# A change to a kernel

A Trainium2 kernel in Tile. Each change is traced through the code before it is run; then its result is given, and at the end why.

## The inputs

From the reference program:

~~~python
kernel_name = 'mk_flamingo_gated_d4_seqx_r8_c030b7'
~~~

The reference program's inputs, by name, type and shape:

~~~text
x: float32 [4, 256, 256]
ctx_512: float32 [4, 256, 64]
g_xattn: float32 [4]
g_ffn: float32 [4]
L0_xattn_W_k: float32 [64, 64]
L0_xattn_b_k: float32 [64]
L0_xattn_ln_gamma: float32 [256]
L0_xattn_ln_beta: float32 [256]
L0_ffn_gate_w: float32 [256, 8]
L0_ffn_gate_b: float32 [8]
L0_ffn_expert_w: float32 [8, 256, 256]
L0_ffn_expert_b: float32 [8, 256]
L1_xattn_Wq: float32 [256, 256]
L1_xattn_Wkv_expand: float32 [512, 64]
L1_xattn_Wout: float32 [256, 256]
L1_ffn_w_gate: float32 [1024, 256]
L1_ffn_w_up: float32 [1024, 256]
L1_ffn_w_down: float32 [256, 1024]
L2_xattn_Wq: float32 [64, 64]
L2_xattn_Wk: float32 [64, 64]
L2_xattn_gamma_raw: float32 []
L2_ffn_w12: float32 [8, 256, 256]
L2_ffn_w3: float32 [8, 256, 128]
L2_ffn_router_w: float32 [8, 256]
L2_ffn_expert_bias: float32 [8]
L2_ffn_sw1: float32 [1024, 256]
L2_ffn_sw2: float32 [1024, 256]
L2_ffn_sw3: float32 [256, 1024]
L3_ffn_W_router: float32 [8, 256]
L3_ffn_W_sgate: float32 [1, 256]
L3_ffn_Ws_gate_up: float32 [256, 1408]
L3_ffn_Ws_down: float32 [704, 256]
L3_ffn_We_gate_up: float32 [8, 256, 352]
L3_ffn_We_down: float32 [8, 176, 256]
~~~

## The kernel

This version passes the check below. Parts that the changes do not touch are left out, as marked.

~~~python
from contextlib import ExitStack, contextmanager
import numpy as np
import concourse.bass as bass
import concourse.tile as tile
from concourse import mybir
from concourse._compat import with_exitstack
from concourse.masks import make_identity
F32 = mybir.dt.float32
BF16 = mybir.dt.bfloat16
U32 = mybir.dt.uint32
AF = mybir.ActivationFunctionType
ALU = mybir.AluOpType
AX = mybir.AxisListType
PSUM = bass.MemoryType.PSUM
P = 128
B, S, D, C = 4, 256, 256, 64
NT = B * S // P
HT = NT // 2
TH = HT * P
KC = D // P
E = 8
H1, D1 = 16, 16
# ... lines 23 to 29 left out
ROUND = 12582912.0
NEG = -1.0e30
LOWEST = -3.0e38
# ... lines 33 to 37 left out
CW_END = CW_K2 + C
CHUNKS2S = [P] * (SH2 // P)
CHUNKS3S = [min(P, SH3 - c) for c in range(0, SH3, P)]
NB = (2 * B * S + E * (P - 1)) // P
@with_exitstack
def flamingo(ctx: ExitStack, tc: tile.TileContext, a: dict, out: bass.AP):
    nc = tc.nc
    const = ctx.enter_context(tc.tile_pool(name="const", bufs=1))
    wpool = ctx.enter_context(tc.tile_pool(name="wpool", bufs=11))
    xtp = ctx.enter_context(tc.tile_pool(name="xtp", bufs=2))
    xnp = ctx.enter_context(tc.tile_pool(name="xnp", bufs=10))
    tmp = ctx.enter_context(tc.tile_pool(name="tmp", bufs=4))
    small = ctx.enter_context(tc.tile_pool(name="small", bufs=4))
    pools = {}
    @contextmanager
    def psum(stage, singles, doubles):
        with ExitStack() as both:
            for n, bufs in ((1, singles), (2, doubles)):
                if bufs:
                    pools[n] = both.enter_context(
                        tc.tile_pool(name=f"ps{n}_{stage}", bufs=bufs, space=PSUM, reuse_waits="tile")
                    )
            yield
    def bank(dtype=F32):
        return pools[1].tile([P, 512 if dtype == F32 else 1024], dtype, tag="b1", name="b1")
    def banks():
        return pools[2].tile([P, 2, 512], F32, tag="b2", name="b2")
    stage = ctx.enter_context(ExitStack())
    stage.enter_context(psum("l0", 4, 2))
    def sm(shape, name, dtype=F32):
        return small.tile([P, *shape], dtype, tag=name, name=name)
    def t512(name):
        return tmp.tile([P, 512], F32, tag="t512", name=name)
    turn = [0]
    def evac(dst, src):
        turn[0] ^= 1
        if turn[0]:
            nc.vector.tensor_copy(dst, src)
        else:
            nc.scalar.copy(dst, src)
    def weights(src, width):
        w = wpool.tile([P, 1024], F32, tag="w", name="w")
        nc.sync.dma_start(w[:, :width], src)
        return w
    x = []
    xv = a["x"].rearrange("b (t p) d -> (b t) p d", p=P)
    for t in range(NT):
        xt = const.tile([P, D], F32, tag=f"x{t}", name=f"x{t}")
        nc.sync.dma_start(xt, xv[t])
        x.append(xt)
    ctxA = const.tile([C + 1, B * S], F32, tag="ctxA", name="ctxA")
    nc.sync.dma_start(ctxA, a["ctxA"])
    cw = const.tile([C + 1, CW_END], F32, tag="cw", name="cw")
    nc.sync.dma_start(cw, a["cw"])
    gates = const.tile([P, 2, 4], F32, tag="gates", name="gates")
    nc.sync.dma_start(gates[:, 0, :], a["g_xattn"].partition_broadcast(P))
    nc.sync.dma_start(gates[:, 1, :], a["g_ffn"].partition_broadcast(P))
    rows = const.tile([P, 2, D], F32, tag="rows", name="rows")
    nc.sync.dma_start(rows[:, 0, :], a["ln_gamma"].partition_broadcast(P))
    nc.sync.dma_start(rows[:, 1, :], a["ln_beta"].partition_broadcast(P))
    router = const.tile([P, KC, 3 * E + 1], F32, tag="router", name="router")
    nc.sync.dma_start(router, a["router"])
    rbias = const.tile([P, 2, E], F32, tag="rbias", name="rbias")
    nc.sync.dma_start(rbias[:, 0, :], a["gate_b"].partition_broadcast(P))
    nc.sync.dma_start(rbias[:, 1, :], a["expert_bias"].partition_broadcast(P))
    gam = const.tile([P, 1], F32, tag="gam", name="gam")
    nc.sync.dma_start(gam, a["gamma_raw"].partition_broadcast(P))
    had = const.tile([P, P], F32, tag="had", name="had")
    nc.sync.dma_start(had, a["hadamard"])
    ident = const.tile([P, P], F32, tag="ident", name="ident")
    make_identity(nc, ident)
    identb = const.tile([P, P], BF16, tag="identb", name="identb")
    nc.vector.tensor_copy(identb, ident)
    ones = const.tile([P, P], F32, tag="ones", name="ones")
    nc.gpsimd.memset(ones, 1.0)
    neghalf = const.tile([P, HT], F32, tag="neghalf", name="neghalf")
    nc.gpsimd.memset(neghalf, -0.5)
    iota = const.tile([P, E], F32, tag="iota", name="iota")
    nc.gpsimd.iota(iota, [[1, E]], base=0, channel_multiplier=0, allow_small_or_imprecise_dtypes=True)
    cmask = const.tile([P, 2, 3, P], BF16, tag="cmask", name="cmask")
# ... lines 118 to 127 left out
    zero = const.tile([P, D], F32, tag="zero", name="zero")
# ... lines 129 to 132 left out
    onesb = const.tile([P, P], BF16, tag="onesb", name="onesb")
    nc.gpsimd.memset(onesb, 1.0)
    before = const.tile([P, P], BF16, tag="before", name="before")
# ... lines 136 to 138 left out
    lower = const.tile([P, E, E], F32, tag="lower", name="lower")
# ... lines 140 to 144 left out
    block = const.tile([P, NB], F32, tag="block", name="block")
    nc.gpsimd.iota(block, [[1, NB]], base=0, channel_multiplier=0, allow_small_or_imprecise_dtypes=True)
    part = const.tile([P, 1], F32, tag="part", name="part")
    nc.gpsimd.iota(part, [[1, 1]], base=0, channel_multiplier=1, allow_small_or_imprecise_dtypes=True)
    def gate(kind, layer):
        return gates[:, kind, layer : layer + 1]
    def layernorm(h):
        mv = sm([HT, 2], "ln_mv")
        for i in range(HT):
            st = sm([6], "ln_st")
            nc.vector.bn_stats(st, x[h * HT + i])
            nc.vector.bn_aggr(mv[:, i, :], st)
        ve = sm([HT], "ln_ve")
        nc.vector.tensor_scalar_add(ve, mv[:, :, 1], 1e-5)
        rstd = sm([HT], "ln_rstd")
        nc.gpsimd.tensor_tensor(rstd, ve, neghalf, ALU.pow)
        tiles = []
        for i in range(HT):
            xn = xnp.tile([P, D], F32, tag="xn", name="xn")
            nc.vector.tensor_scalar(
                xn, x[h * HT + i], mv[:, i, 0:1], rstd[:, i : i + 1], ALU.subtract, ALU.mult
            )
            tiles.append(xn)
        return tiles
    def transposed(tiles):
        xt = xtp.tile([P, KC, TH], F32, tag="xnT", name="xnT")
        for kc in range(KC):
            pt = bank()
            for i, xn in enumerate(tiles):
                nc.tensor.transpose(pt[:, i * P : (i + 1) * P], xn[:, kc * P : (kc + 1) * P], ident)
            evac(xt[:, kc, :], pt)
        return xt
    def project(dst, lhs, rhs):
        for kc in range(KC):
            nc.tensor.matmul(dst, lhs(kc), rhs(kc), start=kc == 0, stop=kc == KC - 1)
    def route(xt, c0, n):
        pl = bank()[:, : HT * n].rearrange("p (t e) -> p t e", e=n)
        for i in range(HT):
            project(
                pl[:, i, :], lambda kc: xt[:, kc, i * P : (i + 1) * P], lambda kc: router[:, kc, c0 : c0 + n]
            )
        return pl
    def in_order():
        return tc.manual_schedule(engines={mybir.EngineType.PE})
    def top2(vals, hot):
        m8 = sm([HT, E], "top_m8")
        i8 = sm([HT, E], "top_i8", U32)
        for i in range(HT):
            nc.vector.max(out=m8[:, i, :], in_=vals[:, i, :])
            nc.vector.max_index(out=i8[:, i, :], in_max=m8[:, i, :], in_values=vals[:, i, :])
        at = sm([HT, 2], "top_at")
        nc.vector.tensor_copy(at, i8[:, :, 0:2])
        io = iota.unsqueeze(1).to_broadcast([P, HT, E])
        for n in range(2):
            nc.vector.tensor_tensor(hot[:, n], io, at[:, :, n : n + 1].to_broadcast([P, HT, E]), ALU.is_equal)
    class Dispatch:
        def __init__(self, name, pool, hot, combine):
            self.name, self.pool = name, pool
            mask = self.sm([NT + 1, E], "d_mask", BF16)
            nc.gpsimd.memset(mask[:, NT, :], 0.0)
            nc.vector.tensor_add(mask[:, :NT, :], hot[:, 0], hot[:, 1])
            pr = bank()[:, : (NT + 1) * E].rearrange("p (t e) -> p t e", e=E)
            for t in (NT, *range(NT)):
                r = (t + 1) % (NT + 1)
                nc.tensor.matmul(
                    pr[:, r:, :], onesb, mask[:, t : t + 1, :].to_broadcast([P, NT + 1 - r, E]),
                    start=t == NT, stop=False, skip_group_check=True,
                )
            nc.tensor.matmul(pr, before, mask, start=False, stop=True, skip_group_check=True)
            nb = self.sm([E], "d_nb")
            nc.vector.tensor_scalar(nb, pr[:, NT, :], 1.0 / P, 0.5 - 0.5 / P, ALU.mult, ALU.add)
            nc.vector.tensor_scalar_add(nb, nb, ROUND)
            nc.vector.tensor_scalar(nb, nb, ROUND, None, ALU.subtract)
            before_e = self.sm([E, E], "d_before")
            nc.vector.tensor_mul(before_e, lower, nb.unsqueeze(1).to_broadcast([P, E, E]))
            first = self.sm([E], "d_first")
            nc.vector.tensor_reduce(first, before_e, AX.X, ALU.add)
            end = self.sm([E], "d_end")
            nc.vector.tensor_add(end, first, nb)
            nc.vector.tensor_scalar_mul(first, first, float(P))
            place = self.sm([NT, E], "d_place")
            nc.vector.tensor_tensor(place, pr[:, :NT, :], first.unsqueeze(1).to_broadcast([P, NT, E]), ALU.add)
            pick = self.sm([2, NT, E], "d_pick")
            nc.vector.tensor_mul(pick, hot, place.unsqueeze(1).to_broadcast([P, 2, NT, E]))
            at = self.sm([2, NT], "d_at")
            nc.vector.tensor_reduce(at, pick, AX.X, ALU.add)
            self.at = self.sm([2, NT], "d_row", U32)
            nc.vector.tensor_copy(self.at, at)
            ended = self.sm([NB, E], "d_ended")
            nc.vector.tensor_tensor(
                ended, block.unsqueeze(2).to_broadcast([P, NB, E]), end.unsqueeze(1).to_broadcast([P, NB, E]),
                ALU.is_ge,
            )
            of = self.sm([NB], "d_expert")
            nc.vector.tensor_reduce(of, ended, AX.X, ALU.add)
            nc.vector.tensor_scalar(of, of, float(E - 1), float(P), ALU.min, ALU.mult)
            self.of = self.sm([NB], "d_of", U32)
            nc.vector.tensor_scalar(self.of, of, part, None, ALU.add)
            nc.vector.tensor_mul(pick, hot, combine.unsqueeze(1).to_broadcast([P, 2, NT, E]))
            self.coef = self.sm([2, NT], "d_coef")
            nc.vector.tensor_reduce(self.coef, pick, AX.X, ALU.add)
        def sm(self, shape, name, dtype=F32):
            return self.pool.tile([P, *shape], dtype, tag=name, name=name, bufs=1)
        def indices(self, ap):
            return bass.IndirectOffsetOnAxis(ap=ap, axis=0)
        def send(self, tiles):
            for t, xn in enumerate(tiles):
                for n in range(2):
                    sent = nc.gpsimd.indirect_dma_start(
                        out=rows_in, out_offset=self.indices(self.at[:, n, t : t + 1]), in_=xn, in_offset=None
                    )
                    if t + n:
                        tc.declare_no_dep(sent.ins, group=self.name, reason="all pairs have rows of their own")
                    tc.add_to_no_dep_group(self.name, sent.ins)
        def experts(self, src, ff, parts):
            hs = ff // parts
            state = {}
            def load(n):
                w = self.pool.tile([P, KC * 2 * ff + parts * D], F32, tag="d_w", name="d_w", bufs=6)
# ... lines 264 to 266 left out
                xb = self.pool.tile([P, D], F32, tag="d_x", name="d_x", bufs=6)
# ... lines 268 to 271 left out
                xbT = self.pool.tile([P, KC, P], F32, tag="d_xT", name="d_xT", bufs=3)
                evac(xbT.rearrange("p k t -> p (k t)"), pt)
                state[n] = w, xbT
            def up(n):
                w, xbT = state[n]
                pg = bank()[:, : 2 * ff]
                project(pg, lambda kc: xbT[:, kc, :], lambda kc: w[:, kc * 2 * ff : (kc + 1) * 2 * ff])
                hb = self.pool.tile([P, ff], F32, tag="d_h", name="d_h", bufs=3)
                nc.scalar.activation(hb, pg[:, :ff], AF.Silu)
                nc.vector.tensor_mul(hb, hb, pg[:, ff:])
                state[n] = w, hb
            def turn_round(n):
                w, hb = state[n]
                pt = bank()[:, : parts * P]
                for c in range(parts):
                    nc.tensor.transpose(pt[:hs, c * P : (c + 1) * P], hb[:, c * hs : (c + 1) * hs], ident)
                hbT = self.pool.tile([P, parts * P], F32, tag="d_hT", name="d_hT", bufs=3)
                evac(hbT[:hs], pt[:hs])
                state[n] = w, hbT
            def down(n):
                w, hbT = state.pop(n)
                po = bank()[:, :D]
                for c in range(parts):
                    c0 = KC * 2 * ff + c * D
                    nc.tensor.matmul(
                        po, hbT[:hs, c * P : (c + 1) * P], w[:hs, c0 : c0 + D], start=c == 0, stop=c == parts - 1
                    )
                y = self.pool.tile([P, D], F32, tag="d_y", name="d_y", bufs=4)
                evac(y, po)
                nc.sync.dma_start(rows_out[n * P : (n + 1) * P, :], y)
# ... lines 302 to 305 left out
        def collect(self):
            for t in range(NT):
                for n in range(2):
                    y = self.pool.tile([P, D], F32, tag="d_yt", name="d_yt", bufs=8)
                    nc.gpsimd.indirect_dma_start(
                        out=y, out_offset=None, in_=rows_out, in_offset=self.indices(self.at[:, n, t : t + 1])
                    )
                    add_scaled(t, y, self.coef[:, n, t : t + 1])
    def add_scaled(t, val, scale):
        nc.vector.scalar_tensor_tensor(x[t], val, scale, x[t], ALU.mult, ALU.add)
    def swiglu(dst, w, hs, xt):
        pg = banks()
        for side in range(2):
            project(
                pg[:hs, side, :],
                lambda kc: w[:, (side * KC + kc) * hs : (side * KC + kc + 1) * hs],
                lambda kc: xt[:, kc, :],
            )
        sil = t512("sil")
        nc.scalar.activation(sil[:hs, :], pg[:hs, 0, :], AF.Silu)
        nc.vector.tensor_mul(dst, pg[:hs, 1, :], sil[:hs, :])
    def shared_weights(name, sizes):
        return [(weights(a[name + "_s"][j, :, : 4 * hs + D], 4 * hs + D), hs) for j, hs in enumerate(sizes)]
    def shared_ffn(pool, ws, h, xt, scale):
        hT = pool.tile([P, len(ws), TH], F32, tag="hT", name="hT")
# ... lines 331 to 341 left out
    def moe_ffn(pool, name, sizes, router, scale, ff, parts, early):
        ws = shared_weights(name, sizes)
        hot = pool.tile([P, 2, NT, E], F32, tag="hot", name="hot", bufs=1)
        combine = pool.tile([P, NT, E], F32, tag="combine", name="combine", bufs=1)
# ... lines 346 to 367 left out
    with tc.tile_pool(name="l0a", bufs=1) as lp:
        kvT = lp.tile([C, B * S], F32, tag="kvT", name="kvT")
# ... lines 370 to 375 left out
        kvn = lp.tile([P, NT, C], F32, tag="kvn", name="kvn")
# ... lines 377 to 383 left out
        for h in range(2):
            xt = transposed(layernorm(h))
            sim = lp.tile([P, HT, S], F32, tag="sim", name="sim", bufs=2)
# ... lines 387 to 430 left out
    graph = const.tile([P, NT, S], F32, tag="graph", name="graph")
    def graph_rows(pool, qkT2, t, rows_of):
# ... lines 433 to 437 left out
        sim = pool.tile([P, S], F32, tag="g_sim", name="g_sim")
        sig = pool.tile([P, S], F32, tag="g_sig", name="g_sig")
        nc.vector.tensor_copy(sim, ps)
        nc.scalar.activation(sig, ps, AF.Sigmoid, scale=1.0 / 16.0)
        left = sim
        for k in range(0, TOPK2, 8):
            m8 = sm([8], "g_m8")
            nc.vector.max(out=m8, in_=left)
            if k + 8 < TOPK2:
                work = pool.tile([P, S], F32, tag="g_work", name="g_work")
# ... lines 448 to 453 left out
    def graph_batch(b, al):
        for it in range(2):
            pt = bank()[:, :S]
            for jt in range(2):
                nc.tensor.transpose(pt[:, jt * P : (jt + 1) * P], al[:, jt, it * P : (it + 1) * P], ident)
            nc.vector.tensor_add(graph[:, 2 * b + it, :], al[:, it, :], pt)
    with tc.tile_pool(name="l0f", bufs=2) as lp:
        eb = lp.tile([P, E * D], F32, tag="eb", name="eb", bufs=1)
        nc.sync.dma_start(eb, a["expert_b"].partition_broadcast(P))
        qkT2 = lp.tile([C, 2, B * S], F32, tag="qkT2", name="qkT2", bufs=1)
# ... lines 464 to 469 left out
        for h in range(2):
            xt = transposed(layernorm(h))
            pl = route(xt, 0, E)
            lg = sm([HT, E], "r_lg")
            nc.vector.tensor_add(lg, pl, rbias[:, 0:1, :].to_broadcast([P, HT, E]))
# ... lines 475 to 479 left out
            for i in range(HT):
                t = h * HT + i
                re = lp.tile([P, E, D], F32, tag="re", name="re")
                for j in range(E // 2):
                    pe = bank()
                    project(
                        pe, lambda kc: xt[:, kc, i * P : (i + 1) * P],
                        lambda kc: ws[j][:, kc * 2 * D : (kc + 1) * 2 * D],
                    )
                    be = t512("be0")
                    nc.vector.tensor_add(be, pe, eb[:, j * 2 * D : (j + 1) * 2 * D])
                    for e in (2 * j, 2 * j + 1):
                        nc.scalar.activation(
                            re[:, e, :], be[:, (e % 2) * D : (e % 2 + 1) * D], AF.Relu, scale=half[:, i, e : e + 1]
                        )
                for n in (4, 2, 1):
                    nc.gpsimd.tensor_add(re[:, :n, :], re[:, :n, :], re[:, n : 2 * n, :])
                add_scaled(t, re[:, 0, :], gate(1, 0))
                if t % 2 == 0:
                    al = lp.tile([P, 2, S], F32, tag="al", name="al")
# ... lines 500 to 502 left out
    with tc.tile_pool(name="l1", bufs=1) as l1:
        wq1 = [l1.tile([P, 2 * FF1], BF16, tag=f"wq1_{n}", name=f"wq1_{n}") for n in range(3)]
        mw = l1.tile([P, 3], F32, tag="mw", name="mw")
        rmw = l1.tile([P, 3], F32, tag="rmw", name="rmw")
        def ternary():
            part = sm([3, 2], "w_part")
            raw = [[weights(a[f"l1_w{n}"][j], FF1) for j in range(2)] for n in range(3)]
            for n in range(3):
                for j in range(2):
                    nc.vector.tensor_reduce(
                        part[:, n, j : j + 1], raw[n][j], AX.X, ALU.add, apply_absolute_value=True
                    )
            psum = bank()
            nc.tensor.matmul(psum[:, :6], ones, part.rearrange("p n j -> p (n j)"), start=True, stop=True)
            nc.vector.tensor_reduce(
                mw, psum[:, :6].rearrange("p (n j) -> p n j", j=2), AX.X, ALU.add
            )
            nc.vector.tensor_scalar(mw, mw, 1.0 / (FF1 * D), 1e-5, ALU.mult, ALU.max)
            nc.vector.reciprocal(rmw, mw)
            for n in range(3):
                for j in range(2):
                    w = raw[n][j]
                    nc.vector.tensor_scalar(w, w, rmw[:, n : n + 1], 1.0, ALU.mult, ALU.min)
                    nc.vector.tensor_scalar(w, w, -1.0, ROUND, ALU.max, ALU.add)
                    nc.vector.tensor_scalar(
                        wq1[n][:, j * FF1 : (j + 1) * FF1], w, ROUND, None, ALU.subtract
                    )
        stage.close()
        with tc.tile_pool(name="l1a", bufs=2) as lp, psum("l1a", 8, 0):
            wq = weights(a["l1_wq"], KC * 4 * P)
            wo = weights(a["l1_wo"], KC * D)
            kT = lp.tile([P, 4, B * S], F32, tag="kT1", name="kT1", bufs=1)
            for j in range(4):
                for h in range(2):
# ... lines 537 to 540 left out
                    )
                    evac(kT[:, j, h * TH : (h + 1) * TH], pk)
            vw = H1 * (D1 + 1)
            va = lp.tile([P, NT, H1, 32], F32, tag="va1", name="va1", bufs=1)
            nc.gpsimd.memset(va, 0.0)
            for t in range(NT):
                pk = bank()[:, :vw]
                nc.tensor.matmul(
                    pk, ctxA[:, t * P : (t + 1) * P], cw[:, CW_V1 : CW_V1 + vw], start=True, stop=True
                )
                evac(va[:, t, :, : D1 + 1], pk.rearrange("p (h d) -> p h d", d=D1 + 1))
            cms = []
            for n in range(2):
                cm = lp.tile([P, 2, 4, 4, 32], F32, tag=f"cm1_{n}", name=f"cm1_{n}", bufs=1)
                nc.gpsimd.memset(cm, 0.0)
                cms.append(cm)
            ternary()
            def group(n):
                return slice(32 * n, 32 * (n + 1))
            def masked(side):
                pn = [bank() for _ in range(4)]
                for n in range(4):
                    nc.tensor.matmul(
                        pn[n][:, : 3 * P].rearrange("p (a k) -> p a k", a=3)[:, 0::2, :], identb,
                        cmask[:, side, 0::2, :], start=True, stop=False,
                    )
                return pn
            def maxima(b):
                tok = slice((b % 2) * S, (b % 2 + 1) * S)
                qT = lp.tile([P, 4, S], F32, tag="qT1", name="qT1")
                for j in range(4):
                    pq = bank()[:, :S]
                    project(
                        pq, lambda kc: wq[:, kc * 512 + j * P : kc * 512 + (j + 1) * P], lambda kc: xt[:, kc, tok]
                    )
                    evac(qT[:, j, :], pq)
                m3 = lp.tile([P, 4, 4, 3], F32, tag="m31", name="m31")
                for j in range(4):
                    pn = masked(0)
                    for n in range(4):
                        nc.tensor.matmul(
                            pn[n][:, :P], qT[group(n), j, :P], kT[group(n), j, b * S : b * S + P],
                            start=False, stop=True,
                        )
                    for n in range(4):
                        nc.tensor.matmul(
                            pn[n][:, P : 3 * P], qT[group(n), j, P:], kT[group(n), j, b * S : (b + 1) * S],
                            start=False, stop=True, skip_group_check=True,
                        )
                    for n in range(4):
                        nc.vector.tensor_reduce(
                            m3[:, j, n, :], pn[n][:, : 3 * P].rearrange("p (a k) -> p a k", a=3), AX.X, ALU.max,
                            negate=True,
                        )
                    if j < 3:
                        yield None
                cm = cms[b % 2]
                nc.vector.tensor_copy(cm[:, 0, :, :, D1], m3[:, :, :, 0])
                nc.vector.tensor_tensor(cm[:, 1, :, :, D1], m3[:, :, :, 1], m3[:, :, :, 2], ALU.min)
                for qt in range(2):
                    pt = bank()
                    for j in range(4):
                        nc.tensor.transpose(
                            pt[:, j * P : (j + 1) * P], cm[:, qt, j].rearrange("p g c -> p (g c)"), ident
                        )
                    qv = qT[:, :, qt * P : (qt + 1) * P]
                    nc.vector.tensor_add(qv, qv, pt.rearrange("p (j q) -> p j q", j=4))
                yield qT
            def attended(b, qT):
                att = [lp.tile([P, H1, D1], F32, tag=f"att1_{qt}", name=f"att1_{qt}") for qt in range(2)]
                for j in range(4):
                    pn = masked(1)
                    for n in range(4):
                        nc.tensor.matmul(
                            pn[n][:, : 2 * P], kT[group(n), j, b * S : b * S + P], qT[group(n), j, :],
                            start=False, stop=True, skip_group_check=True,
                        )
                    for n in range(4):
                        nc.tensor.matmul(
                            pn[n][:, 2 * P : 3 * P], kT[group(n), j, b * S + P : (b + 1) * S], qT[group(n), j, P:],
                            start=False, stop=True,
                        )
                    pT = lp.tile([P, 4, 3 * P], F32, tag="pT1", name="pT1", bufs=3)
                    for n in range(4):
                        nc.scalar.activation(pT[:, n, :], pn[n][:, : 3 * P], AF.Exp, scale=0.25)
                    yield
                    if j % 2 == 0:
                        acc = bank().rearrange("p (j q) -> p j q", j=2)
                    for n in range(4):
                        nc.tensor.matmul(
                            acc[group(n), j % 2, :], va[:, 2 * b, 4 * j + n, :], pT[:, n, : 2 * P],
                            start=True, stop=False,
                        )
                    for n in range(4):
                        nc.tensor.matmul(
                            acc[group(n), j % 2, P:], va[:, 2 * b + 1, 4 * j + n, :], pT[:, n, 2 * P :],
                            start=False, stop=True,
                        )
                    if j % 2 == 0:
                        continue
                    oT = lp.tile([P, 2, S], F32, tag="oT1", name="oT1")
                    evac(oT, acc)
                    pt = bank()
                    for qt in range(2):
                        for jj in range(2):
                            c = (2 * qt + jj) * P
                            nc.tensor.transpose(pt[:, c : c + P], oT[:, jj, qt * P : (qt + 1) * P], ident)
                    ov = pt.rearrange("p (q h c) -> p q h c", q=2, h=8)
                    rec = sm([2, 8, 1], "a1_rec")
                    nc.vector.reciprocal(rec, ov[:, :, :, D1 : D1 + 1])
                    for qt in range(2):
                        nc.vector.tensor_mul(
                            att[qt][:, 4 * (j - 1) : 4 * (j + 1), :], ov[:, qt, :, :D1],
                            rec[:, qt].to_broadcast([P, 8, D1]),
                        )
                for qt in range(2):
                    attf = att[qt].rearrange("p h d -> p (h d)")
                    pt = bank()[:, :D]
                    for kc in range(KC):
                        nc.tensor.transpose(pt[:, kc * P : (kc + 1) * P], attf[:, kc * P : (kc + 1) * P], ident)
                    attT = lp.tile([P, D], F32, tag="attT1", name="attT1")
                    evac(attT, pt)
                    po = bank()[:, :D]
                    project(po, lambda kc: attT[:, kc * P : (kc + 1) * P], lambda kc: wo[:, kc * D : (kc + 1) * D])
                    add_scaled(2 * b + qt, po, gate(0, 1))
            behind = None
            for b in range(B + 1):
                if b < B and b % 2 == 0:
                    xt = transposed(layernorm(b // 2))
                ahead = maxima(b) if b < B else iter(())
                qT = None
                for _ in range(4):
                    qT = next(ahead, None)
                    if behind is not None:
                        next(behind)
                if behind is not None:
                    next(behind, None)
                behind = attended(b, qT) if b < B else None
        stage.enter_context(psum("l1f", 4, 2))
        with tc.tile_pool(name="l1f", bufs=2) as lp:
            gdn = l1.tile([P, 1], F32, tag="gdn", name="gdn")
            nc.vector.tensor_scalar(gdn, mw[:, 2:3], gate(1, 1), 1.0 / 128.0, ALU.mult, ALU.mult)
            def rounded(dst, src, scale, work):
                nc.vector.tensor_scalar(work, src, scale, ROUND, ALU.mult, ALU.add)
                nc.vector.tensor_scalar(dst, work, ROUND, 127.0, ALU.subtract, ALU.min)
            for h in range(2):
                tiles = layernorm(h)
                amax = sm([HT], "q_amax")
                for i in range(HT):
                    nc.vector.tensor_reduce(
                        amax[:, i : i + 1], tiles[i], AX.X, ALU.max, apply_absolute_value=True
                    )
                nc.vector.tensor_scalar_max(amax, amax, 1e-5)
# ... lines 694 to 700 left out
                for i in range(HT):
                    q = lp.tile([P, D], BF16, tag="xq", name="xq", bufs=4)
                    rounded(q, tiles[i], qs[:, i : i + 1], tiles[i])
                    xq.append(q)
                    diag = t512("diag")[:, :P]
                    nc.vector.tensor_scalar_mul(diag, ident, dq[:, i : i + 1])
                    nc.tensor.matmul(psb[:, i * P : (i + 1) * P], ones, diag, start=True, stop=True)
                sbc = t512("sbc")
                evac(sbc, psb)
                xqT = lp.tile([P, KC, TH], BF16, tag="xqT", name="xqT")
                for kc in range(KC):
                    pt = bank(BF16)
                    for i in range(HT):
                        nc.tensor.transpose(pt[:, i * P : (i + 1) * P], xq[i][:, kc * P : (kc + 1) * P], identb)
                    evac(xqT[:, kc, :], pt[:, :TH])
                z = lp.tile([P, FF1 // P, TH], F32, tag="z", name="z", bufs=3)
                for c in range(FF1 // P):
                    pg = banks()
                    for n in range(2):
                        project(
                            pg[:, n, :],
                            lambda kc: wq1[n][:, kc * FF1 + c * P : kc * FF1 + (c + 1) * P],
                            lambda kc: xqT[:, kc, :],
                        )
                    gs = t512("gs1")
                    nc.vector.tensor_mul(gs, pg[:, 0, :], sbc)
                    nc.scalar.activation(gs, gs, AF.Silu, scale=mw[:, 0:1])
                    nc.vector.tensor_mul(z[:, c, :], pg[:, 1, :], gs)
                for s in (1, 2, 4):
                    zn = lp.tile([P, FF1 // P, TH], F32, tag="z", name="z", bufs=3)
# ... lines 731 to 737 left out
                for i in range(HT):
# ... lines 739 to 744 left out
                    hm = sm([1], "q_hm")
                    nc.vector.tensor_reduce(hm, pf, AX.XY, ALU.max, apply_absolute_value=True)
                    nc.vector.tensor_scalar(hm, hm, cs[:, i : i + 1], 1e-5, ALU.mult, ALU.max)
                    hs = sm([1], "q_hs")
                    nc.vector.reciprocal(hs, hm)
                    nc.vector.tensor_scalar(hs, hs, cs[:, i : i + 1], 128.0, ALU.mult, ALU.mult)
                    work = lp.tile([P, FF1], F32, tag="hwork", name="hwork")
                    hq = lp.tile([P, FF1], BF16, tag="hq", name="hq")
# ... lines 753 to 756 left out
                    hqT = lp.tile([P, FF1], BF16, tag="hqT", name="hqT")
                    evac(hqT, pt)
                    po = bank()[:, :D]
                    for c in range(FF1 // P):
                        nc.tensor.matmul(
# ... lines 762 to 768 left out
    cg = const.tile([P, 2], F32, tag="cg", name="cg")
# ... lines 770 to 777 left out
    with tc.tile_pool(name="l2f", bufs=2) as lp:
        def router2(h, xt, hot, combine):
            nc.scalar.activation(combine, route(xt, E, E), AF.Sigmoid)
            sel = sm([HT, E], "r_lg")
            nc.vector.tensor_add(sel, combine, rbias[:, 1:2, :].to_broadcast([P, HT, E]))
            top2(sel, hot)
# ... lines 784 to 791 left out
    with tc.tile_pool(name="l3a", bufs=2) as lp, psum("l3a", 8, 0):
        kT = lp.tile([P, 2, B * S], F32, tag="kT3", name="kT3", bufs=1)
        nc.sync.dma_start(kT, a["l3_kT"])
        va = lp.tile([P, NT, KV3, 32], F32, tag="va3", name="va3", bufs=1)
        nc.sync.dma_start(va, a["l3_v"])
        pads = []
        for n in range(4):
            pad = lp.tile([P, 2, G3, 4, 32], F32, tag=f"pad3_{n}", name=f"pad3_{n}", bufs=1)
            nc.gpsimd.memset(pad, 0.0)
            pads.append(pad)
        def queries(qT, ah, qt, pad):
            pt = bank()
            for g in range(G3):
                nc.tensor.transpose(
                    pt[:, g * P : (g + 1) * P], pad[:, ah, g].rearrange("p k c -> p (k c)"), ident
                )
            evac(qT[:, ah, :, qt * P : (qt + 1) * P], pt.rearrange("p (g q) -> p g q", g=G3))
        def group(k):
            return slice(32 * k, 32 * (k + 1))
        class Maxima:
            def __init__(self, b):
                self.b = b
                self.units = [(ah, qt, g0) for ah in range(2) for qt in range(2) for g0 in (0, 2)]
                self.qT = lp.tile([P, 2, G3, S], F32, tag="qT3", name="qT3")
                self.qm = lp.tile([P, 2, G3, S], F32, tag="qm3", name="qm3")
                self.pads = pads[2 * (b % 2) : 2 * (b % 2) + 2]
                for qt, pad in enumerate(self.pads):
                    if b > 1:
                        nc.gpsimd.memset(pad[:, :, :, :, D3], 0.0)
                    for ah in range(2):
                        src = tiles[2 * (b % 2) + qt].rearrange("p (a k g d) -> p a g k d", a=2, k=4, g=G3)
                        nc.gpsimd.tensor_copy(pad[:, ah, :, :, :D3], src[:, ah])
                    for ah in range(2):
                        queries(self.qT, ah, qt, pad)
            def score(self, u, k, pn, half):
                ah, qt, g0 = self.units[u]
                nc.tensor.matmul(
                    pn[:, half * S : (half + 1) * S], self.qT[group(k), ah, g0 + half, qt * P : (qt + 1) * P],
                    kT[group(k), ah, self.b * S : (self.b + 1) * S], start=True, stop=True,
                )
            def reduce(self, u, k, pn):
                ah, qt, g0 = self.units[u]
                nc.vector.tensor_reduce(
                    self.pads[qt][:, ah, g0 : g0 + 2, k, D3], pn.rearrange("p (g s) -> p g s", g=2),
                    AX.X, ALU.max, negate=True,
                )
            def late(self, u):
                ah, qt, g0 = self.units[u]
                if g0:
                    queries(self.qm, ah, qt, self.pads[qt])
        class Sums:
            def __init__(self, b, qm):
                self.b, self.qm = b, qm
                self.units = [(ah, g0, kt) for ah in range(2) for g0 in (0, 2) for kt in range(2)]
                self.att = [lp.tile([P, H3, D3], F32, tag=f"att3_{qt}", name=f"att3_{qt}") for qt in range(2)]
                self.pT = {}
            def score(self, u, k, pn):
                ah, g0, kt = self.units[u]
                c = self.b * S + kt * P
                nc.tensor.matmul(
                    pn, kT[group(k), ah, c : c + P], self.qm[group(k), ah, g0 : g0 + 2, :], start=True, stop=True
                )
            def reduce(self, u, k, pn):
                if u not in self.pT:
                    self.pT[u] = lp.tile([P, 4, 2 * S], F32, tag="pT3", name="pT3", bufs=3)
                nc.scalar.activation(self.pT[u][:, k, :], pn, AF.Exp, scale=D3**-0.5)
            def sum(self, u):
                ah, g0, kt = self.units[u]
                if kt == 0:
                    self.acc = bank()
                pT = self.pT.pop(u)
                for k in range(4):
                    nc.tensor.matmul(
                        self.acc[group(k), :], va[:, 2 * self.b + kt, 4 * ah + k, :], pT[:, k, :],
                        start=kt == 0, stop=kt == 1,
                    )
                if kt:
                    self.oT = lp.tile([P, 2, S], F32, tag="oT3", name="oT3")
                    evac(self.oT.rearrange("p g q -> p (g q)"), self.acc)
            def late(self, u):
                ah, g0, kt = self.units[u]
                if kt == 0:
                    return
                pt = bank()
                for qt in range(2):
                    for g in range(2):
                        c = (2 * qt + g) * P
                        nc.tensor.transpose(pt[:, c : c + P], self.oT[:, g, qt * P : (qt + 1) * P], ident)
                ov = pt.rearrange("p (q g k c) -> p q k g c", q=2, g=2, k=4)
                rec = sm([2, 4, 2, 1], "a3_rec")
                nc.vector.reciprocal(rec, ov[:, :, :, :, D3 : D3 + 1])
                nc.vector.tensor_scalar_mul(rec, rec, gate(0, 3))
                for qt in range(2):
                    to = self.att[qt].rearrange("p (a k g) d -> p a k g d", a=2, k=4)[:, ah, :, g0 : g0 + 2, :]
                    nc.vector.tensor_mul(to, ov[:, qt, :, :, :D3], rec[:, qt].to_broadcast([P, 4, 2, D3]))
                if u == len(self.units) - 1:
                    for qt in range(2):
                        xt = x[2 * self.b + qt]
                        nc.gpsimd.tensor_add(xt, xt, self.att[qt].rearrange("p h d -> p (h d)"))
        def matmul_set(m, mk, s, sk, u):
            ms, ss = {k: bank() for k in mk}, {k: bank() for k in sk}
            for k in mk:
                m.score(u, k, ms[k], 0)
            for k in sk:
                s.score(u, k, ss[k])
            for k in mk:
                m.score(u, k, ms[k], 1)
            for k in mk:
                m.reduce(u, k, ms[k])
            for k in sk:
                s.reduce(u, k, ss[k])
# ... lines 903 to 935 left out
    with tc.tile_pool(name="l3f", bufs=2) as lp:
        sgate = lp.tile([P, NT], F32, tag="sgate", name="sgate", bufs=1)
        def router3(h, xt, hot, combine):
            pl = route(xt, 2 * E, E + 1)
            nmax = sm([HT], "r_max")
# ... lines 941 to 951 left out
        def scale3(h, i):
            return sgate[:, h * HT + i : h * HT + i + 1]
# ... lines 954 to 957 left out
def _kc(w):
    n = w.shape[1]
    return w.reshape(KC, P, n).transpose(1, 0, 2).reshape(P, KC * n)
def _chunks(up_gate, down, sizes):
    gate, up = up_gate
    out = np.zeros((len(sizes), P, 4 * max(sizes) + D), np.float32)
    c = 0
    for j, hs in enumerate(sizes):
        out[j, :, : 2 * hs] = _kc(gate[:, c : c + hs])
        out[j, :, 2 * hs : 4 * hs] = _kc(up[:, c : c + hs])
        out[j, :hs, 4 * hs : 4 * hs + D] = down[c : c + hs]
        c += hs
    return out
def _blocks(up, down):
    n = up.shape[2]
    out = np.zeros((E, P, KC * n + down.shape[1] * D), np.float32)
    out[:, :, : KC * n] = up.reshape(E, KC, P, n).transpose(0, 2, 1, 3).reshape(E, P, KC * n)
    out[:, : down.shape[2], KC * n :] = down.transpose(0, 2, 1, 3).reshape(E, down.shape[2], -1)
    return out.reshape(E * P, -1)
# ... lines 977 to 982 left out
    wkv, wq = i["L1_xattn_Wkv_expand"], i["L1_xattn_Wq"]
# ... lines 984 to 1004 left out
    va = np.zeros((B * S, KV3, 32), np.float32)
# ... lines 1006 to 1039 left out
def kernel(**inputs):
# ... lines 1041 to 1044 left out
    args = {
        n: nc.dram_tensor(f"in_{n}_dram", v.shape, mybir.dt.from_np(v.dtype), kind="ExternalInput").ap()
        for n, v in arrays.items()
    }
    out = nc.dram_tensor("out_dram", (B, S, D), F32, kind="ExternalOutput").ap()
# ... lines 1050 to 1054 left out
~~~

## The check

Each version is built for the chip and then run in the instruction-level simulator with its race detector on. The run must end, and the outputs must be finite and agree with the reference within bounds. A version can fail by a data race, a semaphore race, a deadlock, NaN or inf, wrong values, a read of memory that it has not written, or a refusal by the build. The simulator fills memory that was never written with NaN and refuses most reads of bytes that still belong to an earlier tile. Tile gives a tile its slot at its first write; tiles of one tag take their slots in the order in which the code first writes them, while other ready work may be reordered; a deadlock over slots is found when the kernel is built. The race detector takes semaphore waits and drains, with what follows from them, as order. Queue order serves between TensorE's matmuls and transposes, except in the row-tile case below; on another engine it does not order a compute instruction's write after an earlier compute instruction's read, whatever the distance. It also counts as data races, when nothing orders them, two engines on one PSUM bank and 32-partition quadrant, reads included; two matmuls from different row tiles of one tiling mode into one bank and quadrant; and two Pool instructions in which different Q7 cores both read or both write the same 16 partitions, the cores being counted from each operand's start partition. A wait on an engine's compute instruction covers its earlier compute instructions. Most reads of SBUF or PSUM bytes last written under another tensor's name are refused, padding included.

## Change 1, to the kernel above

~~~diff
--- before.py
+++ after.py
@@ -551,7 +551,7 @@
                 evac(va[:, t, :, : D1 + 1], pk.rearrange("p (h d) -> p h d", d=D1 + 1))
             cms = []
             for n in range(2):
-                cm = lp.tile([P, 2, 4, 4, 32], F32, tag=f"cm1_{n}", name=f"cm1_{n}", bufs=1)
+                cm = lp.tile([P, 2, 4, 32], F32, tag=f"cm1_{n}", name=f"cm1_{n}", bufs=1)
                 nc.gpsimd.memset(cm, 0.0)
                 cms.append(cm)
             ternary()
@@ -565,17 +565,20 @@
                         cmask[:, side, 0::2, :], start=True, stop=False,
                     )
                 return pn
-            def maxima(b):
-                tok = slice((b % 2) * S, (b % 2 + 1) * S)
-                qT = lp.tile([P, 4, S], F32, tag="qT1", name="qT1")
-                for j in range(4):
-                    pq = bank()[:, :S]
-                    project(
-                        pq, lambda kc: wq[:, kc * 512 + j * P : kc * 512 + (j + 1) * P], lambda kc: xt[:, kc, tok]
-                    )
-                    evac(qT[:, j, :], pq)
-                m3 = lp.tile([P, 4, 4, 3], F32, tag="m31", name="m31")
-                for j in range(4):
+            class Maxima:
+                def __init__(self, b, xt):
+                    self.b = b
+                    tok = slice((b % 2) * S, (b % 2 + 1) * S)
+                    self.qT = lp.tile([P, 4, S], F32, tag="qT1", name="qT1", bufs=3)
+                    for j in range(4):
+                        pq = bank()[:, :S]
+                        project(
+                            pq, lambda kc: wq[:, kc * 512 + j * P : kc * 512 + (j + 1) * P],
+                            lambda kc: xt[:, kc, tok],
+                        )
+                        evac(self.qT[:, j, :], pq)
+                def score(self, j):
+                    b, qT = self.b, self.qT
                     pn = masked(0)
                     for n in range(4):
                         nc.tensor.matmul(
@@ -587,28 +590,28 @@
                             pn[n][:, P : 3 * P], qT[group(n), j, P:], kT[group(n), j, b * S : (b + 1) * S],
                             start=False, stop=True, skip_group_check=True,
                         )
+                    m3 = lp.tile([P, 4, 3], F32, tag="m31", name="m31")
                     for n in range(4):
                         nc.vector.tensor_reduce(
-                            m3[:, j, n, :], pn[n][:, : 3 * P].rearrange("p (a k) -> p a k", a=3), AX.X, ALU.max,
+                            m3[:, n, :], pn[n][:, : 3 * P].rearrange("p (a k) -> p a k", a=3), AX.X, ALU.max,
                             negate=True,
                         )
-                    if j < 3:
-                        yield None
-                cm = cms[b % 2]
-                nc.vector.tensor_copy(cm[:, 0, :, :, D1], m3[:, :, :, 0])
-                nc.vector.tensor_tensor(cm[:, 1, :, :, D1], m3[:, :, :, 1], m3[:, :, :, 2], ALU.min)
-                for qt in range(2):
-                    pt = bank()
-                    for j in range(4):
+                    cm = cms[j % 2]
+                    nc.vector.tensor_copy(cm[:, 0, :, D1], m3[:, :, 0])
+                    nc.vector.tensor_tensor(cm[:, 1, :, D1], m3[:, :, 1], m3[:, :, 2], ALU.min)
+                def late(self, j):
+                    pt = bank()[:, :S]
+                    for qt in range(2):
                         nc.tensor.transpose(
-                            pt[:, j * P : (j + 1) * P], cm[:, qt, j].rearrange("p g c -> p (g c)"), ident
-                        )
-                    qv = qT[:, :, qt * P : (qt + 1) * P]
-                    nc.vector.tensor_add(qv, qv, pt.rearrange("p (j q) -> p j q", j=4))
-                yield qT
-            def attended(b, qT):
-                att = [lp.tile([P, H1, D1], F32, tag=f"att1_{qt}", name=f"att1_{qt}") for qt in range(2)]
-                for j in range(4):
+                            pt[:, qt * P : (qt + 1) * P], cms[j % 2][:, qt].rearrange("p g c -> p (g c)"), ident
+                        )
+                    nc.vector.tensor_add(self.qT[:, j, :], self.qT[:, j, :], pt)
+            class Sums:
+                def __init__(self, b, qT):
+                    self.b, self.qT = b, qT
+                    self.att = [lp.tile([P, H1, D1], F32, tag=f"att1_{qt}", name=f"att1_{qt}") for qt in range(2)]
+                def score(self, j):
+                    b, qT = self.b, self.qT
                     pn = masked(1)
                     for n in range(4):
                         nc.tensor.matmul(
@@ -620,62 +623,91 @@
                             pn[n][:, 2 * P : 3 * P], kT[group(n), j, b * S + P : (b + 1) * S], qT[group(n), j, P:],
                             start=False, stop=True,
                         )
-                    pT = lp.tile([P, 4, 3 * P], F32, tag="pT1", name="pT1", bufs=3)
+                    self.pT = lp.tile([P, 4, 3 * P], F32, tag="pT1", name="pT1", bufs=3)
                     for n in range(4):
-                        nc.scalar.activation(pT[:, n, :], pn[n][:, : 3 * P], AF.Exp, scale=0.25)
-                    yield
+                        nc.scalar.activation(self.pT[:, n, :], pn[n][:, : 3 * P], AF.Exp, scale=0.25)
+                    return self.pT
+                def sum(self, j, pT):
+                    b = self.b
                     if j % 2 == 0:
-                        acc = bank().rearrange("p (j q) -> p j q", j=2)
+                        self.acc = bank().rearrange("p (j q) -> p j q", j=2)
                     for n in range(4):
                         nc.tensor.matmul(
-                            acc[group(n), j % 2, :], va[:, 2 * b, 4 * j + n, :], pT[:, n, : 2 * P],
+                            self.acc[group(n), j % 2, :], va[:, 2 * b, 4 * j + n, :], pT[:, n, : 2 * P],
                             start=True, stop=False,
                         )
                     for n in range(4):
                         nc.tensor.matmul(
-                            acc[group(n), j % 2, P:], va[:, 2 * b + 1, 4 * j + n, :], pT[:, n, 2 * P :],
+                            self.acc[group(n), j % 2, P:], va[:, 2 * b + 1, 4 * j + n, :], pT[:, n, 2 * P :],
                             start=False, stop=True,
                         )
+                    if j % 2:
+                        self.oT = lp.tile([P, 2, S], F32, tag="oT1", name="oT1")
+                        evac(self.oT, self.acc)
+                def late(self, j):
                     if j % 2 == 0:
-                        continue
-                    oT = lp.tile([P, 2, S], F32, tag="oT1", name="oT1")
-                    evac(oT, acc)
+                        return
                     pt = bank()
                     for qt in range(2):
                         for jj in range(2):
                             c = (2 * qt + jj) * P
-                            nc.tensor.transpose(pt[:, c : c + P], oT[:, jj, qt * P : (qt + 1) * P], ident)
+                            nc.tensor.transpose(pt[:, c : c + P], self.oT[:, jj, qt * P : (qt + 1) * P], ident)
                     ov = pt.rearrange("p (q h c) -> p q h c", q=2, h=8)
                     rec = sm([2, 8, 1], "a1_rec")
                     nc.vector.reciprocal(rec, ov[:, :, :, D1 : D1 + 1])
                     for qt in range(2):
                         nc.vector.tensor_mul(
-                            att[qt][:, 4 * (j - 1) : 4 * (j + 1), :], ov[:, qt, :, :D1],
+                            self.att[qt][:, 4 * (j - 1) : 4 * (j + 1), :], ov[:, qt, :, :D1],
                             rec[:, qt].to_broadcast([P, 8, D1]),
                         )
-                for qt in range(2):
-                    attf = att[qt].rearrange("p h d -> p (h d)")
-                    pt = bank()[:, :D]
-                    for kc in range(KC):
-                        nc.tensor.transpose(pt[:, kc * P : (kc + 1) * P], attf[:, kc * P : (kc + 1) * P], ident)
-                    attT = lp.tile([P, D], F32, tag="attT1", name="attT1")
-                    evac(attT, pt)
-                    po = bank()[:, :D]
-                    project(po, lambda kc: attT[:, kc * P : (kc + 1) * P], lambda kc: wo[:, kc * D : (kc + 1) * D])
-                    add_scaled(2 * b + qt, po, gate(0, 1))
-            behind = None
-            for b in range(B + 1):
-                if b < B and b % 2 == 0:
-                    xt = transposed(layernorm(b // 2))
-                ahead = maxima(b) if b < B else iter(())
-                qT = None
-                for _ in range(4):
-                    qT = next(ahead, None)
-                    if behind is not None:
-                        next(behind)
-                if behind is not None:
-                    next(behind, None)
-                behind = attended(b, qT) if b < B else None
+                def turn(self):
+                    self.attT = []
+                    for qt in range(2):
+                        attf = self.att[qt].rearrange("p h d -> p (h d)")
+                        pt = bank()[:, :D]
+                        for kc in range(KC):
+                            nc.tensor.transpose(
+                                pt[:, kc * P : (kc + 1) * P], attf[:, kc * P : (kc + 1) * P], ident
+                            )
+                        attT = lp.tile([P, D], F32, tag="attT1", name="attT1")
+                        evac(attT, pt)
+                        self.attT.append(attT)
+                def output(self):
+                    for qt in range(2):
+                        attT = self.attT[qt]
+                        po = bank()[:, :D]
+                        project(
+                            po, lambda kc: attT[:, kc * P : (kc + 1) * P], lambda kc: wo[:, kc * D : (kc + 1) * D]
+                        )
+                        add_scaled(2 * self.b + qt, po, gate(0, 1))
+            with in_order():
+                steps = 4 * (B + 1)
+                plan = [([], []) for _ in range(steps + 5)]
+                xt = transposed(layernorm(0))
+                mx, sums, following = Maxima(0, xt), None, None
+                for n in range(steps + 5):
+                    b, j = divmod(n, 4)
+                    if j == 0 and 0 < n <= steps:
+                        sums = Sums(b - 1, mx.qT) if n < steps else None
+                        mx, following = following, None
+                    if mx is not None:
+                        mx.score(j)
+                        plan[n + 1][1].append(lambda m=mx, j=j: m.late(j))
+                    for todo in plan[n][0]:
+                        todo()
+                    if sums is not None:
+                        pT = sums.score(j)
+                        plan[n + 1][0].append(lambda s=sums, j=j, pT=pT: s.sum(j, pT))
+                        plan[n + 1][1].append(lambda s=sums, j=j: s.late(j))
+                        if j == 3:
+                            plan[n + 2][1].append(sums.turn)
+                            plan[n + 3][1].append(sums.output)
+                    for todo in plan[n][1]:
+                        todo()
+                    if j == 1 and b + 1 < B:
+                        if b % 2:
+                            xt = transposed(layernorm((b + 1) // 2))
+                        following = Maxima(b + 1, xt)
         stage.enter_context(psum("l1f", 4, 2))
         with tc.tile_pool(name="l1f", bufs=2) as lp:
             gdn = l1.tile([P, 1], F32, tag="gdn", name="gdn")
~~~

### Trace

1. The hunks in order:
 - `cm` shrinks from `[P,2,4,4,32]` to `[P,2,4,32]`, still two tiles, `bufs=1`.
 - `maxima` becomes a class. Its constructor projects `qT` (tag `qT1`, now `bufs=3`), `score(j)` fills a per-j `m3` `[P,4,3]` and `cms[j % 2]`, and `late(j)` transposes into half a bank and adds into `qT[:, j, :]`.
 - `attended` becomes `Sums` with `score`, `sum`, `late`, `turn` and `output` (tags `pT1`, `oT1`, `att1_*`, `attT1`, PSUM tag `b1`).
 - The generator loop becomes a 25-step `plan` loop inside `in_order()`.

2. Space. The `cm` tiles drop from 2×4096 to 2×1024 bytes, a saving of 6144. The third `qT1` slot adds 4×256×4 = 4096 bytes. `m31` does not grow, so the total falls. PSUM stays at 8 single banks.

3. Shapes in `Maxima.score`. `cm[:, 0, :, D1]` is [P,4], stride 32, and `m3[:, :, 0]` is [P,4]. The `ALU.min` line also has [P,4] on all operands. `m3` is written for n = 0..3 with three values each, so all of it is written before the copies. The operands are SBUF on VectorE, which is legal. `cm` columns other than 16 stay zero from `nc.gpsimd.memset(cm, 0.0)`, and no later line writes them.

4. Does the transpose put each value where it was? The old code put `cm[:, qt, j]` at columns j·128 and added to `qT[:, :, qt·128..]`. The new code puts `cms[j % 2][:, qt]` at columns qt·128 of a 256-column slice and adds to `qT[:, j, :]`, also 256 wide. Partition 32n+16 receives the negated maximum of head 4j+n for query qt·128+q both ways. The values agree.

5. Does the early add spoil later maxima? `score(j)` reads `qT[group(n), j, ...]` only, and `late(j)` changes slice j only, after `score(j)` in code order. Slices j+1 onward are untouched.

6. Loop by hand, `steps` = 20, `plan` indices 0..24.
 - n=0: `Maxima(0)`, `score(0)`, `plan[1][1]` gets `late(0)`.
 - n=1: `score(1)`, `late(0)`, then `following = Maxima(1, xt)` with the first `xt`, since b%2 = 0; its `tok` is 256..511.
 - n=4: `Sums(0, mx.qT)` takes batch 0's qT and `mx` becomes `Maxima(1)`. `sums.score(0)` reads slice 0, finished at n=1. `mx.late(3)` runs at n=4, before `sums.score(3)` at n=7.
 - n=5: `sum(0)`, `score(1)`, then `xt = transposed(layernorm(1))` and `Maxima(2)`.
 - n=9: `Maxima(3)` with the same second `xt`.

7. Does `layernorm(1)` at n=5 read x too early? It reads x[4..7]. Batches 0 and 1 update x[0..3]; x[4] and x[5] are first updated by `Sums(2).output`. `Sums(2)` starts at n=12, its j=3 is n=15, and `output` lands in `plan[18]`. Closed.

8. End of the loop. At n=13, b+1 = 4 fails `< B`, so `following` stays None. At n=16, `Sums(3, mx.qT)` is evaluated while `mx` is still `Maxima(3)`, then `mx` becomes None. At n=20, `n < steps` is false, so `mx.qT` is not touched and `sums` is None. The last jobs are in `plan[20]`, `plan[21]` (turn) and `plan[22]` (output), all within 25 entries and all run. No batch is dropped.

9. Late binding. The lambdas bind `m=mx`, `s=sums`, `j=j`, `pT=pT` as defaults, and `sums.turn` is a bound method. At n=8, `plan[8][0]` runs `sum(3)` on the old object though `sums` has changed. `self.acc` and `self.oT` are per object: `sum(1)` at n=6 list 0 evacuates, `late(1)` at n=6 list 1 reads. `late(3)` is n=8, `turn` n=9, `output` n=10, so `att` is complete before `attf` is read.

10. The reused `cms`. Step n writes `cms[j % 2]`; its previous reader `late(j-2)` was issued at n-1, and batch boundaries go from j=3 (cm 1) to j=0 (cm 0), keeping alternation. These are ordinary tile accesses, so the write-after-read gets a wait.

11. Slot lifetimes, looking for a deadlock.
 - `qT1`: qT(3) at n=9 needs qT(0)'s slot, last read at n=7. At n=5 exactly three are live. With two slots this would fail; with three it closes.
 - `pT1`: `sum` of the previous step precedes the new `score`, so three slots suffice.
 - `attT1`: two are made in `turn` and read in `output` at n+1; the next turn is four steps later.
 - `oT1`, `att1_*`: each is read before its second successor is written; `Sums(0)`'s att is last read at n=9.
 - `xnT`: the first is last read at n=1, and only two are made.

12. PSUM under fixed TensorE order. `acc` is opened at n=5 and evacuated at n=6. In between come 4 banks for `sums.score`, one for `late`, two for the `xnT` transposes, four projections and four maxima banks, more than 8 allocations. Would the held bank block them? Slots come from a free pool, and each other tile is freed by readers depending only on earlier PE work. The greatest live set is `acc` + 4 + short-lived ones, within 8. The replaced code also opened `acc` and then took eight more banks before its second summing, so the allocator must skip a held bank there as well. Code order is itself feasible, so pinning PE to it adds no cycle.

13. Accumulation bits. `masked` uses `start=True` on 128 output partitions, clearing the bank in all quadrants, as the Trainium skill's PSUM page describes; the middle 128 columns are then overwritten and the masked ones added. In `acc`, for each quadrant j%2 = 0 completes both matmuls at n=5 before j%2 = 1 starts at n=6. The later clear drops bits, not data, and nothing adds to the first half again. The two summing passes of one j are not interrupted within a quadrant.

14. Row tiles. The K=32 products of `group(n)` go to separate banks `pn[n]`. `acc` uses K=128 with distinct quadrants. The `late` half-bank has one VectorE reader after both transposes.

15. Names: `in_order` is defined in the outer function and returns the manual PE schedule; `group` and `masked` precede the classes. The later `Maxima` and `Sums` of `l3a` are rebound only after this loop ends. The left-out lines are not involved in this rewrite.

16. Weighing: no fault remains. The riskiest new access is the write of qT(3) into batch 0's slot at n=9; `bufs=3` and the last read at n=7 close it. The next riskiest is the long-held `acc` under fixed PE order, closed by step 12. The forecast is a pass, with a small residue for the scheduler under the manual order.

Verdict before the run: it passes the check (chance of passing: 88 in 100).

### Result

The version passed the check.

## Why change 1 passed

A near version deadlocked:

~~~text
DeadlockException: Deadlock detected!
Tile w_6005 (needed by I-6006, InstDMACopy from kernel.py::80) is waiting for a slot of tag 'w' (without tag= or offset=, a tile's tag is its name) of pool 'wpool' (bufs=11); all of that tag's slots are held by w_1218, w_1220, w_3283, w_3285, w_3287, w_3289, w_3291, w_3293, w_3295, w_3297, w_6003.
Tile qT1_1642 (needed by I-1646, InstTensorCopy from kernel.py::77) is waiting for a slot of tag 'qT1' (without tag= or offset=, a tile's tag is its name) of pool 'l1a' (bufs=2); all of that tag's slots are held by qT1_1359, qT1_1426.
[cut]
~~~

From that version to this one:

~~~diff
--- before.py
+++ after.py
@@ -570,5 +570,5 @@
                     self.b = b
                     tok = slice((b % 2) * S, (b % 2 + 1) * S)
-                    self.qT = lp.tile([P, 4, S], F32, tag="qT1", name="qT1")
+                    self.qT = lp.tile([P, 4, S], F32, tag="qT1", name="qT1", bufs=3)
                     for j in range(4):
                         pq = bank()[:, :S]
~~~

The place most easily broken is the third `qT1` tile. `following = Maxima(b + 1, xt)` runs at j = 1. At n = 5, code order has three query tiles live:
- batch 0's, still read by `sums.score(2)` and `sums.score(3)` at n = 6 and 7;
- batch 1's, which `mx` is scoring;
- batch 2's, now first written by `evac(self.qT[:, j, :], pq)`.

`bufs=3` gives each a slot. Batch 3's tile at n = 9 comes after batch 0's last read.

The near version differs only by lacking `bufs=3`. Its message shows `qT1_1642` waiting with `qT1_1359` and `qT1_1426` holding both slots of `'l1a' (bufs=2)`. These are likely the tiles of batches 2, 0 and 1.

The likely cycle closes through PSUM. The unevacuated projections hold four `b1` banks and `acc` a fifth, leaving three. `masked` at n = 6 asks for four. Under `in_order()` TensorE cannot step past it to the scores that would free batch 0's tile. The message is cut and names no bank. The `w` wait is likely a consequence.

The deciding rule is that a tag's slots must cover all tiles live at once in the fixed order when the copies that wait for a slot hold PSUM banks that TensorE needs before it reaches the reads that would free one. It comes from the code and the message. The deadlock was found in the build, so no program reached a chip.

The trace in hindsight. The forecast was right. Step 11 decided it: "At n=5 exactly three are live. With two slots this would fail". The near version's message supports this.

The recount agrees: 4096 bytes for the third `qT1` slot, `plan` indices 0..24, batch 2's `output` at n = 18, and 4 + 1 + 2 + 4 + 4 = 15 banks between opening `acc` and its evacuation.

Step 16 names qT(3) at n = 9 as riskiest, while the slot shortage would already strike at qT(2), n = 5, as step 11 had found. Step 12's "pinning PE to it adds no cycle" was argued loosely, and the pass settles it for the build. No step rested on left-out lines.

To carry over. When a software pipeline creates the next batch's tile before the previous batch's last read, under a manual TensorE order, count the tiles of that tag live at that trip and compare with its `bufs`, counting also the PSUM banks held by the copies that wait for the slot.
